# A change to a kernel

A Trainium2 kernel in raw Bass. Each change is traced through the code before it is run; then its result is given, and at the end why.

## The inputs

From the reference program:

~~~python
kernel_name = 'mk_conv_seq_d4_conv_nchw512_24daa1'
~~~

The reference program's inputs, by name, type and shape:

~~~text
x: float32 [2, 512, 32, 32]
L0_conv_bn1_g: float32 [512]
L0_conv_bn1_b: float32 [512]
L0_conv_bn2_g: float32 [512]
L0_conv_bn2_b: float32 [512]
L0_conv_qw: float32 [8, 64, 64]
L0_conv_kw: float32 [8, 64, 64]
L0_conv_vw: float32 [8, 64, 64]
L0_conv_out_w: float32 [512, 512]
L0_conv_out_b: float32 [512]
L0_conv_off_dw_w: float32 [64, 1, 6, 6]
L0_conv_off_dw_b: float32 [64]
L0_conv_off_pw_w: float32 [2, 64]
L0_conv_cpb_w1: float32 [2, 128]
L0_conv_cpb_b1: float32 [128]
L0_conv_cpb_w2: float32 [128, 128]
L0_conv_cpb_b2: float32 [128]
L0_conv_cpb_w3: float32 [128, 1]
L0_conv_cpb_b3: float32 [1]
L0_conv_mlp_w1: float32 [2048, 512]
L0_conv_mlp_b1: float32 [2048]
L0_conv_mlp_w2: float32 [512, 2048]
L0_conv_mlp_b2: float32 [512]
L1_conv_dw_w: float32 [256, 1, 3, 3]
L1_conv_dw_b: float32 [256]
L1_conv_pw_w: float32 [512, 256, 1, 1]
L1_conv_pw_b: float32 [512]
L1_conv_off_w: float32 [18, 512, 3, 3]
L1_conv_off_b: float32 [18]
L1_conv_dc_w: float32 [512, 512, 3, 3]
L1_conv_dc_b: float32 [512]
L1_conv_ln_g: float32 [512]
L1_conv_ln_b: float32 [512]
L1_conv_a_dw_w: float32 [256, 1, 3, 3]
L1_conv_a_dw_b: float32 [256]
L1_conv_a_pw_w: float32 [512, 256, 1, 1]
L1_conv_a_pw_b: float32 [512]
L2_conv_wq: float32 [64, 512]
L2_conv_bq: float32 [64]
L2_conv_wk: float32 [64, 512]
L2_conv_bk: float32 [64]
L2_conv_wv: float32 [512, 512]
L2_conv_bv: float32 [512]
L2_conv_gamma: float32 [1]
L3_conv_gn_scale: float32 [512]
L3_conv_gn_bias: float32 [512]
L3_conv_W_qkv: float32 [512, 1536]
L3_conv_b_qkv: float32 [1536]
L3_conv_W_out: float32 [512, 512]
L3_conv_b_out: float32 [512]
~~~

## The kernel

This version passes the check below. Parts that the changes do not touch are left out, as marked.

~~~python
from contextlib import ExitStack
import math
import numpy as np
import concourse.bass as bass
from concourse import mybir
F32 = mybir.dt.float32
F32R = mybir.dt.float32r
BF16 = mybir.dt.bfloat16
I32 = mybir.dt.int32
U32 = mybir.dt.uint32
ALU = mybir.AluOpType
ACT = mybir.ActivationFunctionType
AX = mybir.AxisListType
P = 128
B, C, H, W = 2, 512, 32, 32
HW = H * W
TOK = B * HW
CT = C // P
NF = 512
NT = TOK // NF
GROUPS, DH = 8, 64
# ... lines 22 to 28 left out
    def sb(self, name, shape, dt=F32, side=None):
        return self.stack.enter_context(self.nc.sbuf_tensor(f"{self.tag}_{name}", shape, dt, side=side))
    def ps(self, name, shape):
        return self.stack.enter_context(self.nc.psum_tensor(f"{self.tag}_{name}", shape, F32))
    def sem(self, name):
        sem = self.stack.enter_context(self.nc.semaphore(f"{self.tag}_{name}"))
        self.used.append(sem)
        return sem
# ... lines 37 to 45 left out
def layer0_sampling(nc, d, g):
    with ExitStack() as stack:
        s = Scope(nc, stack, "smp")
        Q, KBD, VBD, POS, PX, W1P = g["Q"], g["KBD"], g["VBD"], g["POS"], g["POSX"], g["W1P"]
        vec, ident = g["vec"], g["ident"]
        V = g["V"]
# ... lines 52 to 74 left out
        zeroed, s1_ready, xn_ready = s.sem("zeroed"), s.sem("s1_ready"), s.sem("xn_ready")
        q_mm, q_ready, qp_ready = s.sem("q_mm"), s.sem("q_ready"), s.sem("qp_ready")
        tap, gelu_done, pwb_ready, off_mm, tanh_done = (s.sem("tap"), s.sem("gelu_done"),
                                                        s.sem("pwb_ready"), s.sem("off_mm"), s.sem("tanh_done"))
# ... lines 79 to 173 left out
        def _(act):
# ... lines 175 to 183 left out
            act.activation(OFG.rearrange("p (a j) -> p a j", j=NJ),
                           OFF[:].rearrange("p (a y) x -> p a (y x)", y=9)[:, :, 0:NJ], ACT.Gelu,
                           bias=V("off_dw_b")).then_inc(gelu_done, 1)
# ... lines 187 to 329 left out
        POS, POSX, W1P, V = g["POS"], g["POSX"], g["W1P"], g["V"]
# ... lines 331 to 518 left out
def layer0_attention(nc, d, g):
    with ExitStack() as stack:
        s = Scope(nc, stack, "att")
        Q, KBD, VBD, AO, ident = g["Q"], g["KBD"], g["VBD"], g["AO"], g["ident"]
        NC = HW // P
# ... lines 524 to 526 left out
        AT = s.sb("at", [P, 2, HW])
# ... lines 528 to 538 left out
        def _(sp):
            for a in range(PAIRS):
                if a >= 3:
                    sp.wait_ge(sim_mm, a - 2)
                sp.dma_start(BS[:, a % 3, :], g["bias"].rearrange("(a p) n -> a p n", p=P)[a]).then_inc(bias_in[a % 3], 16)
# ... lines 544 to 584 left out
        def _(v):
            def shift(a):
# ... lines 587 to 589 left out
                v.tensor_reduce(MX[:, u, :], sim, AX.X, ALU.max).then_inc(maxed, 1)
# ... lines 591 to 595 left out
            def divide(a):
                u = a % 2
                v.wait_ge(exp_done, a + 1)
                v.tensor_reduce(SU[:, u, :], E[:, a % 3], AX.X, ALU.add).then_inc(summed, 1)
                v.wait_ge(summed, a + 1)
                v.reciprocal(SU[:, u, :], SU[:, u, :]).then_inc(inverted, 1)
# ... lines 602 to 611 left out
        def _(act):
# ... lines 613 to 615 left out
            def outputs(a):
                for n in range(2):
                    act.wait_ge(pv_mm, 2 * a + n + 1)
                    act.copy(af[:, a * HW + n * NF:a * HW + (n + 1) * NF], pv[:, n, :]).then_inc(out_ready, 1)
# ... lines 620 to 632 left out
def layer0_mlp(nc, d, g):
    with ExitStack() as stack:
        s = Scope(nc, stack, "mlp")
        X, AO, WO, W1, W2, V = g["X"], g["AO"], g["WO"], g["W1"], g["W2"], g["V"]
        HT = HID // P
        RING = 6
        TILES = CT + 2 * HT
# ... lines 640 to 645 left out
        py = s.ps("py", [P, CT, NF])
# ... lines 647 to 654 left out
        def weights(i):
            if i < CT:
                return WO[:, i, :]
            if i in firsts:
                m = firsts.index(i)
                return W1[:, :, m * P:(m + 1) * P]
            return W2[:, seconds.index(i), :]
# ... lines 662 to 665 left out
        def _(pe):
# ... lines 667 to 674 left out
            with pe.Fori(0, NT) as n:
                def split(i):
                    pe.wait_ge(w_a, n * TILES + i + 1)
                    pe.wait_ge(w_b, n * TILES + i + 1)
# ... lines 679 to 716 left out
        def _(act):
            act.sem_inc(hid_ready, 4)
            with act.Fori(0, NT) as n:
                col = bass.ds(n * NF, NF)
                def split(i):
                    free(i)
                    act.copy(like(WA, i), weights(i)).then_inc(w_a, 1)
# ... lines 724 to 736 left out
                for k in range(CT):
                    act.copy(AA[:, k, :], AO[:, k, col]).then_inc(ao_a, 1)
# ... lines 739 to 741 left out
                for m in range(CT):
                    act.wait_ge(xn_ready, n * CT + m + 1)
                    act.copy(XA[:, m, :], FULL[:, m % 2, :]).then_inc(xn_a, 1)
                for m in range(HT):
                    if CT + 2 * m + 2 < TILES:
# ... lines 747 to 749 left out
                    act.activation(FULL[:, m % 2, :], ph[:, m % 4, :], ACT.Gelu, bias=V("mlp_b1", m)).then_inc(hid_ready, 1)
                    if CT + 2 * m + 3 < TILES:
                        split(CT + 2 * m + 3)
        @block.gpsimd
        def _(pool):
            with pool.Fori(0, NT) as n:
                for i in range(TILES):
                    pool.wait_ge(w_a, n * TILES + i + 1)
                    pool.tensor_tensor(like(WB, i), weights(i), like(WA, i).bitcast(F32), ALU.subtract).then_inc(w_b, 1)
        @block.vector
        def _(v):
# ... lines 761 to 764 left out
            with v.Fori(0, NT) as n:
# ... lines 766 to 773 left out
                for m in range(CT):
                    v.wait_ge(proj_mm, n * CT + m + 1 + CT)
                    v.scalar_tensor_tensor(X[:, m, col], ph[:, m, :], V("out_b", m), X[:, m, col], ALU.add, ALU.add
# ... lines 777 to 780 left out
                    v.tensor_scalar(FULL[:, m % 2, :], X[:, m, col], s2[:, m:m + 1], V("bn2_b", m), ALU.mult, ALU.add
# ... lines 782 to 793 left out
                for m in range(CT):
                    v.scalar_tensor_tensor(X[:, m, col], py[:, m, :], V("mlp_b2", m), X[:, m, col], ALU.add, ALU.add
                                           ).then_inc(y_ready, 1)
def layer1(nc, d, g):
    with ExitStack() as stack:
        s = Scope(nc, stack, "dc")
        X, GATE, V, ident, WX = g["X"], g["GATE"], g["V"], g["ident"], g["X_AS_WEIGHTS"]
        HP = H + 4
        TAPS, K2 = 9, 2
        CHUNKS = HW // P
        S = NT * TAPS * 4
        SLOTS, GR, YR = 3, 4, 4
        def early(*tiles):
            with ExitStack() as room:
# ... lines 808 to 824 stand in the diff
        RS = s.sb("rs", [P, CT, B])
        OF = s.sb("of", [P, NF])
        OT = s.sb("ot", [P, NT, 18, 4])
        A = {n: s.sb(n, [P, S]) for n in ("py", "px", "fy", "fx", "gy", "gx")}
        IY = s.sb("iy", [P, 2, S], I32)
        GRID = s.sb("grid", [P, 3, S])
        IDX, WT = s.sb("idx", [P, 2, S], U32), s.sb("wt", [P, 4, S])
# ... lines 832 to 838 stand in the diff
        x_spill = nc.dram_tensor("x_spill", (P, CT * TOK), F32).ap()
        table = [[nc.dram_tensor(f"conv_out{u}{b}", (HP * HP, C), F32).ap() for b in range(B)] for u in range(SLOTS)]
        ORDER = [(tap, b) for tap in range(TAPS - 2) for b in range(B)] + [(tap, b) for b in range(B)
                                                                         for tap in range(TAPS - 2, TAPS)]
        TILES = len(ORDER) * CHUNKS
        PLACE = {o: i for i, o in enumerate(ORDER)}
# ... lines 845 to 850 stand in the diff
        off_mm, of_ready, oft_mm, ot_ready = s.sem("off_mm"), s.sem("of_ready"), s.sem("oft_mm"), s.sem("ot_ready")
        at, pooled, pool_dw, gate_mm, ga_ready, gsum, gate = (s.sem("at"), s.sem("pooled"), s.sem("pool_dw"),
                                                              s.sem("gate_mm"), s.sem("ga_ready"), s.sem("gsum"),
                                                              s.sem("gate"))
        borders, idx_ready = s.sem("borders"), s.sem("idx_ready")
        wh_ready, wl_ready = s.sem("wh_ready"), s.sem("wl_ready")
        y_mm, ys_ready = s.sem("y_mm"), s.sem("ys_ready")
# ... lines 858 to 864 stand in the diff
        block = s.block()
        HALVES = [(b, t) for b in range(B) for t in range(K2)]
        LAST = [(PLACE[TAPS - 1, n // 2]) * CHUNKS + (n % 2) * 4 + 4 for n in range(NT)]
        def tap_tiles(tap):
            return (max(PLACE[tap, b] for b in range(B)) + 1) * CHUNKS
        @block.sync
        def _(sp):
            sp.dma_start(PW[:], d["pw_wT"].rearrange("(k p) o -> p k o", p=P)).then_inc(in_a, 16)
            sp.dma_start(APW[:], d["a_pw_wT"].rearrange("(k p) o -> p k o", p=P)).then_inc(in_a, 16)
            sp.dma_start(x_spill, X[:].rearrange("p t n -> p (t n)")).then_inc(spilled, 16)
            sp.dma_start(GRID[:], d["sample_grid"]).then_inc(grid_in, 16)
            sp.dma_start(DCB[:], d["dc_b_rows"]).then_inc(dcb_in, 16)
            def weights(tap):
                if tap:
                    sp.wait_ge(wh_ready, tap)
# ... lines 880 to 886 stand in the diff
            gaps = H - 1
            for u in range(SLOTS):
                for b in range(B):
                    rows = table[u][b]
                    sp.dma_start(rows[0:edge, :], ZERO[0:edge, :]).then_inc(borders, 16)
                    sp.dma_start(rows[HP * HP - edge:, :], ZERO[0:edge, :]).then_inc(borders, 16)
# ... lines 893 to 899 stand in the diff
                pixels = table[tap % SLOTS][b].rearrange("(y x) c -> y x c", x=HP)
                for c in range(CHUNKS):
                    j = i * CHUNKS + c
# ... lines 903 to 909 stand in the diff
            sp.wait_ge(borders, 16 * 3 * SLOTS * B)
            sp.wait_ge(wr_in, 16 * TAPS)
# ... lines 912 to 918 stand in the diff
            def weights_low(tap):
                pool.wait_ge(wh_ready, tap + 1)
# ... lines 921 to 931 stand in the diff
            pool.wait_ge(borders, 16 * 3 * SLOTS * B)
            for i, (tap, b) in enumerate(ORDER):
                for r in range(YR):
                    pool.wait_ge(stored[r], 64 * (i + 1) * CHUNKS // YR)
                for c in range(CHUNKS):
                    u = i * CHUNKS + c
                    n, q = b * 2 + c // 4, c % 4
                    col = (n * TAPS + tap) * 4 + q
                    if u >= GR:
                        pool.wait_ge(sampled, u - GR + 1)
                    pool.nop(nofuse=True)
                    for y in range(2):
# ... lines 944 to 958 stand in the diff
                    for k in range(K2):
# ... lines 960 to 971 stand in the diff
                for tap in range(TAPS):
                    ky, kx = divmod(tap, 3)
                    for n in range(NT):
                        b, half = divmod(n, 2)
                        mm = pe.matmul(po[32 * n:32 * n + 32, :], OFW[:, k, tap, :],
                                       DP[:, k, b, 1 + ky + 16 * half:17 + ky + 16 * half, 1 + kx:1 + kx + W],
                                       start=(k == 0 and tap == 0), stop=(k == CT - 1 and tap == TAPS - 1))
            mm.then_inc(off_mm, 1)
            pe.wait_ge(of_ready, 1)
# ... lines 981 to 986 stand in the diff
                pe.wait_ge(wh_ready, tap + 1)
                pe.wait_ge(wl_ready, tap + 1)
                for c in range(CHUNKS):
                    j = i * CHUNKS + c
                    pixels = slice(b * HW + c * P, b * HW + (c + 1) * P)
                    if j >= CT:
                        pe.wait_ge(ys_ready, j - CT + 1)
                    for k in range(CT):
                        pe.matmul(py[:, j % CT, :], DH[:, k, pixels], WH[:, tap % 2, k, :], start=(k == 0), stop=False)
                        pe.matmul(py[:, j % CT, :], DH[:, k, pixels], WL[:, tap % 2, k, :], start=False, stop=False)
                        mm = pe.matmul(py[:, j % CT, :], DL[:, k, pixels], WH[:, tap % 2, k, :],
                                       start=False, stop=(k == CT - 1))
                    mm.then_inc(y_mm, 1)
            for n in range(NT):
                for q in range(4):
                    pe.wait_ge(normed, n * 4 + q + 1)
                    for m in range(CT):
                        if q == 0 and n:
# ... lines 1005 to 1027 stand in the diff
                    act.wait_ge(pw_mm, n * CT + m + 1)
# ... lines 1029 to 1057 stand in the diff
                                   bias=LN[:, n, q:q + 1]).then_inc(normed, 1)
            def gates(n):
                act.wait_ge(n_mm, n + 1)
                for m in range(CT):
                    if n:
                        act.wait_ge(x_ready, (n - 1) * CT + m + 1)
                    else:
                        act.wait_ge(wl_ready, TAPS)
                    act.activation(OUT[:, m, :], pn[:, m, :], ACT.Sigmoid, bias=V("ln_b", m), scale=V("ln_g", m)
                                   ).then_inc(sig, 1)
            for i, (tap, b) in enumerate(ORDER):
                for c in range(CHUNKS):
                    j = i * CHUNKS + c
                    act.wait_ge(y_mm, j + 1)
                    if j >= YR:
                        act.wait_ge(stored[j % YR], 64 * (j // YR))
# ... lines 1074 to 1085 stand in the diff
                    ky, kx = divmod(tap, 3)
                    src = XP[:, t * B + b, ky:ky + H, kx:kx + W]
                    if tap == 0:
                        v.tensor_scalar(o, src, V("dw_w", t * TAPS), V("dw_b", t), ALU.mult, ALU.add).then_inc(dw_step, 1)
# ... lines 1090 to 1116 stand in the diff
            for b in range(B):
                for m in range(CT):
                    v.wait_ge(dh_ready, b * CT + m + 1)
                    v.tensor_tensor(DL[:, m, b * HW:(b + 1) * HW].rearrange("p (h w) -> p h w", h=H),
# ... lines 1121 to 1132 stand in the diff
            for a, name in enumerate(("y", "x")):
                pos = A["p" + name][:].rearrange("p (m q) -> p m q", q=4)
                v.tensor_tensor(pos, OT[:].rearrange("p n o q -> p (n o) q")[:, a::2, :],
                                GRID[:, a, :].rearrange("p (m q) -> p m q", q=4), ALU.add).then_inc(at, 1)
            n = K2 * B + 2
            v.wait_ge(at, n)
            for name in "yx":
                v.tensor_scalar(A["p" + name][:], A["p" + name][:], -2.0, float(H), ALU.max, ALU.min).then_inc(at, 1)
            n += 2
            v.wait_ge(at, n)
            for a, name in enumerate("yx"):
                v.tensor_copy(IY[:, a, :], A["p" + name][:]).then_inc(at, 1)
            n += 2
            v.wait_ge(at, n)
            for a, name in enumerate("yx"):
                v.tensor_copy(A["f" + name][:], IY[:, a, :]).then_inc(at, 1)
            n += 2
            v.wait_ge(at, n)
            for name in "yx":
                v.tensor_tensor(A["g" + name][:], A["f" + name][:], A["p" + name][:], ALU.is_gt).then_inc(at, 1)
            n += 2
            v.wait_ge(at, n)
            for name in "yx":
                v.tensor_tensor(A["f" + name][:], A["f" + name][:], A["g" + name][:], ALU.subtract).then_inc(at, 1)
            n += 2
            v.wait_ge(at, n)
            for name in "yx":
                v.tensor_tensor(A["p" + name][:], A["p" + name][:], A["f" + name][:], ALU.subtract).then_inc(at, 1)
            v.scalar_tensor_tensor(A["fy"][:], A["fy"][:], float(HP), A["fx"][:], ALU.mult, ALU.add).then_inc(at, 1)
            n += 3
            v.wait_ge(at, n)
            v.tensor_tensor(A["fy"][:], A["fy"][:], GRID[:, 2, :], ALU.add).then_inc(at, 1)
            for name in "yx":
                v.tensor_scalar(A["g" + name][:], A["p" + name][:], -1.0, 1.0, ALU.mult, ALU.add).then_inc(at, 1)
            n += 3
            v.wait_ge(at, n)
            v.tensor_copy(IDX[:, 0, :], A["fy"][:]).then_inc(at, 1)
            v.tensor_scalar(IDX[:, 1, :], A["fy"][:], float(HP), None, ALU.add).then_inc(at, 1)
            n += 2
            v.wait_ge(at, n)
            v.sem_inc(idx_ready, 1)
            for k, (ny, nx) in enumerate((("gy", "gx"), ("gy", "px"), ("py", "gx"), ("py", "px"))):
# ... lines 1175 to 1180 stand in the diff
                col = (n * TAPS + tap) * 4 + q
                o = ACC[:, n * 4 + q, :]
                v.wait_ge(gathered[u % GR], 32 * (u // GR + 1))
                for k in range(4):
                    if k:
                        v.wait_ge(part, u * 3 + k)
# ... lines 1187 to 1230 stand in the diff
        X, V, ident = g["X"], g["V"], g["ident"]
        D, NC = DH, HW // P
        PARAM = 10.0
        WQ, WK = s.sb("wq", [P, CT, D]), s.sb("wk", [P, CT, D])
        WV = s.sb("wv", [P, CT, C])
        BK, BV = s.sb("bk", [P, D]), s.sb("bv", [D, C])
        KT = s.sb("kt", [P, B, NC, D])
        KM, KR = s.sb("km", [P, B, NC, D]), s.sb("kr", [P, B, NC, D])
        QT = s.sb("qt", [D, NT, NF])
        QM, QR = s.sb("qm", [D, NT, NF]), s.sb("qr", [D, NT, NF])
        XT = s.sb("xt", [P, B, NC, C])
        KX = s.sb("kx", [D, B, C])
        KXT = s.sb("kxt", [P, B, CT, D])
        KV = s.sb("kv", [D, B, C])
        KS = s.sb("ks", [D, B])
        KSB = s.sb("ksb", [D, B, D])
        RN = s.sb("rn", [D, NT, NF])
        QN = QM
        ONE = s.sb("one", [P, 1])
        pq, pk = s.ps("pq", [D, NF]), s.ps("pk", [P, NC, D])
        px, pa = s.ps("px", [P, 2, C]), s.ps("pa", [P, 2, NF])
        pkx, pks = s.ps("pkx", [D, C]), s.ps("pks", [D, NF])
        w_in, one, q_mm, q_raw, k_mm, k_raw = (s.sem("w_in"), s.sem("one"), s.sem("q_mm"), s.sem("q_raw"),
# ... lines 1254 to 1259 left out
        n_mm, rn_ready, qn_ready, at_mm, x_ready = (s.sem(n) for n in ("n_mm", "rn_ready", "qn_ready", "at_mm", "x_ready"))
# ... lines 1261 to 1273 left out
        def _(pe):
            def queries(n):
                if n:
                    pe.wait_ge(q_raw, n)
                for k in range(CT):
                    mm = pe.matmul(pq[:], WQ[:, k, :], X[:, k, n * NF:(n + 1) * NF], start=(k == 0), stop=(k == CT - 1))
                mm.then_inc(q_mm, 1)
            def keys(b):
                if b:
                    pe.wait_ge(k_raw, b)
                for c in range(NC):
                    at = b * HW + c * P
                    for k in range(CT):
                        mm = pe.matmul(pk[:, c, :], X[:, k, at:at + P], WK[:, k, :], start=(k == 0), stop=(k == CT - 1))
                mm.then_inc(k_mm, 1)
            def pixels(b):
                for c in range(NC):
# ... lines 1291 to 1293 left out
                    for k in range(CT):
                        mm = pe.transpose(px[:, i % 2, k * P:(k + 1) * P], X[:, k, b * HW + c * P:b * HW + (c + 1) * P],
# ... lines 1296 to 1318 left out
            def outputs(b):
                pe.wait_ge(ksb_ready, b + 1)
                for n in range(2 * b, 2 * b + 2):
                    pe.wait_ge(q_ready, n + 1)
                    if n >= 2:
                        pe.wait_ge(rn_ready, n - 1)
                    pe.matmul(norms[n % 2], KSB[:, b, :], QR[:, n, :], start=True, stop=True).then_inc(n_mm, 1)
                pe.wait_ge(kv_ready, b + 1)
                for n in range(2 * b, 2 * b + 2):
                    pe.wait_ge(qn_ready, n + 1)
                    for m in range(CT):
                        i = n * CT + m
                        if i >= 2:
                            pe.wait_ge(x_ready, i - 1)
                        pe.matmul(pa[:, i % 2, :], KV[:, b, m * P:(m + 1) * P], QN[:, n, :], start=True, stop=True
                                  ).then_inc(at_mm, 1)
            pe.wait_ge(w_in, 80)
            pe.wait_ge(one, 1)
# ... lines 1337 to 1348 left out
        def _(pool):
            pool.memset(ONE[:], 1.0).then_inc(one, 1)
# ... lines 1351 to 1354 left out
        def _(act):
            def keys(b):
                act.wait_ge(k_low, b + 1)
                act.activation(KM[:, b], KM[:, b], ACT.Exp, scale=PARAM).then_inc(k_exp, 1)
            def query_bias(n):
                act.wait_ge(q_mm, n + 1)
                act.activation(QT[:, n, :], pq[:], ACT.Identity, bias=V("bq")[0:D, :]).then_inc(q_raw, 1)
            def query_exp(n):
                act.wait_ge(q_low, n + 1)
                act.activation(QM[:, n, :], QM[:, n, :], ACT.Exp, scale=PARAM).then_inc(q_exp, 1)
            act.wait_ge(w_in, 80)
            for b in range(B):
                keys(b)
                query_bias(2 * b)
                for c in range(0, NC, 2):
                    i = b * NC + c
                    act.wait_ge(xt_mm, i + 1)
                    act.copy(XT[:, b, c, :], px[:, 0, :]).then_inc(xt_a, 1)
                query_bias(2 * b + 1)
                act.wait_ge(kx_mm, b + 1)
                act.copy(KX[:, b, :], pkx[:]).then_inc(kx_ready, 1)
                act.wait_ge(kxt_mm, b + 1)
                act.copy(KXT[:, b], px[:, 0, 0:CT * D].rearrange("p (k o) -> p k o", k=CT)).then_inc(kxt_ready, 1)
# ... lines 1378 to 1380 left out
        def _(v):
            def outputs(b):
                for n in range(2 * b, 2 * b + 2):
                    v.wait_ge(n_mm, n + 1)
                    v.reciprocal(RN[:, n, :], norms[n % 2]).then_inc(rn_ready, 1)
                    v.wait_ge(rn_ready, n + 1)
                    v.wait_ge(q_ready, n + 1)
                    v.tensor_tensor(QN[:, n, :], QR[:, n, :], RN[:, n, :], ALU.mult).then_inc(qn_ready, 1)
                for n in range(2 * b, 2 * b + 2):
                    for m in range(CT):
                        o = X[:, m, n * NF:(n + 1) * NF]
                        v.wait_ge(at_mm, n * CT + m + 1)
                        v.scalar_tensor_tensor(o, pa[:, (n * CT + m) % 2, :], V("gamma"), o, ALU.mult, ALU.add
                                               ).then_inc(x_ready, 1)
# ... lines 1395 to 1427 left out
def layer3_front(nc, d, g):
    with ExitStack() as stack:
        s = Scope(nc, stack, "gn")
        X, V = g["X"], g["V"]
        qk_parts, v_heads = g["qk_parts"], g["v_heads"]
        NC, HEADS, RING = HW // P, C // DH, 4
        HN = s.sb("hn", [P, CT, TOK])
        WQK, WV, BV, AVG = g["W_QK"], g["W_V"], g["B_V"], g["GROUP_AVG"]
        ST = s.sb("st", [P, CT, NT, 6])
        MV, GM = s.sb("mv", [P, CT, B, 2]), s.sb("gm", [P, CT, B, 2])
        DV, RS, SH = s.sb("dv", [P, CT, B]), s.sb("rs", [P, CT, B]), s.sb("sh", [P, CT, B])
        R1, R2 = s.sb("r1", [P, RING, NF], F32R), s.sb("r2", [P, RING, NF], F32R)
        VE = s.sb("ve", [P, RING, C])
        pg = s.ps("pg", [P, 2, NF])
        pq = s.ps("pq", [P, RING, NF])
        pv = s.ps("pv", [P, 2, C])
        stats, mv_ready, avg_mm, step = (s.sem(n) for n in ("stats", "mv_ready", "avg_mm", "step"))
        std, hn_a, hn_v, qk_mm, r1_ready, r2_ready = (s.sem(n) for n in ("std", "hn_a", "hn_v", "qk_mm", "r1_ready", "r2_ready"))
# ... lines 1446 to 1449 left out
        CHUNKS = B * NC
        PER = 2 * CT // RING
        @block.sync
        def _(sp):
            sp.dma_start(g["x_dram"], X[:].rearrange("p t n -> p (t n)")).then_inc(x_out, 16)
# ... lines 1455 to 1470 left out
            for r in range(RING):
                sp.wait_ge(v_out[r], 16 * CHUNKS // RING)
                sp.wait_ge(part_out[r], 32 * NT * PER + 16)
# ... lines 1474 to 1498 left out
        def _(act):
            act.wait_ge(step, 4)
            act.activation(RS[:], DV[:], ACT.Sqrt, bias=V("eps6")).then_inc(std, 1)
            act.wait_ge(step, 8)
            for b in range(B):
                for m in range(2, CT):
                    act.activation(HN[:, m, b * HW:(b + 1) * HW], X[:, m, b * HW:(b + 1) * HW], ACT.Identity,
                                   bias=SH[:, m, b:b + 1], scale=RS[:, m, b:b + 1]).then_inc(hn_a, 1)
            with act.Fori(0, NT) as n:
                for m in range(2 * CT):
                    act.wait_ge(qk_mm, n * 2 * CT + m + 1)
                    act.wait_ge(part_out[m % RING], n * 32 * PER + 32 * (m // RING) + 16)
                    act.activation(R1[:, m % RING, :], pq[:, m % RING, :], ACT.Identity, bias=V("b_qk", m)).then_inc(r1_ready, 1)
        @block.vector
        def _(v):
            for m in range(CT):
                for n in range(NT):
                    v.bn_stats(ST[:, m, n, :], X[:, m, n * NF:(n + 1) * NF]).then_inc(stats, 1)
            v.wait_ge(stats, CT * NT)
            for m in range(CT):
                for b in range(B):
                    v.bn_aggr(MV[:, m, b, :], ST[:, m, b * 2:b * 2 + 2, :].rearrange("p a q -> p (a q)")).then_inc(mv_ready, 1)
            v.wait_ge(avg_mm, 1)
            v.tensor_copy(GM[:], pg[:, 0, 0:CT * B * 2].rearrange("p (m b q) -> p m b q", m=CT, b=B)).then_inc(step, 1)
            v.wait_ge(step, 1)
            v.tensor_tensor(DV[:], MV[:, :, :, 0], GM[:, :, :, 0], ALU.subtract).then_inc(step, 1)
# ... lines 1525 to 1529 left out
            v.wait_ge(std, 1)
# ... lines 1531 to 1553 left out
def layer3_attention(nc, d, g):
    with ExitStack() as stack:
        s = Scope(nc, stack, "sa")
        AO, ident = g["AO"], g["ident"]
        qk_parts, v_heads = g["qk_parts"], g["v_heads"]
        af = AO[:].rearrange("p t n -> p (t n)")
        NC = HW // P
        STEPS = 2 * NC
        UNITS = 2 * NC
        SLOTS = 3
# ... lines 1564 to 1571 left out
        ACC = s.sb("acc", [P, 2, 2, NF])
        MX = s.sb("mx", [P, UNITS])
        MM = s.sb("mm", [P, 2, UNITS], F32R)
        MT = s.sb("mt", [2 * UNITS, 2, P], F32R)
        RC = s.sb("rc", [P, NF])
        ONE, ZERO = s.sb("one", [P, DH]), s.sb("zero", [2, HW])
# ... lines 1578 to 1581 left out
        ones_set, rows_set, zeroed = s.sem("ones_set"), s.sem("rows_set"), s.sem("zeroed")
# ... lines 1583 to 1594 left out
        PIECES = 4
        PW = NF // PIECES
# ... lines 1597 to 1673 left out
        def _(pe):
            def first_pass(pair, n):
                u, c = divmod(n, NC)
                j, cols, out = pair % SLOTS, slice(c * P, (c + 1) * P), bank(pair, n)
# ... lines 1678 to 1689 left out
            def second_pass(pair, u, c):
                half, k = divmod(c, NC)
                j, keys, cols = pair % SLOTS, slice(k * P, (k + 1) * P), slice(half * NF, (half + 1) * NF)
# ... lines 1693 to 1769 left out
        def _(v):
# ... lines 1771 to 1790 left out
            def invert(pair, half, piece):
                h = pair * 2 + half
                cols = slice(piece * PW, (piece + 1) * PW)
# ... lines 1794 to 1798 left out
            def scale(pair, half):
                h = pair * 2 + half
                at = pair * HW + half * NF
# ... lines 1802 to 1824 left out
def layer3_project(nc, d, g, out):
    with ExitStack() as stack:
        s = Scope(nc, stack, "op")
        X, AO, V = g["X"], g["AO"], g["V"]
        WO = g["W_OUT"]
        py = s.ps("py", [P, 2 * CT, NF])
        y_mm, x_ready, stored = s.sem("y_mm"), s.sem("x_ready"), s.sem("stored")
# ... lines 1832 to 1866 left out
        self.at, self.n, self.tile = {}, 0, None
    def add(self, name, width):
        self.at[name] = self.n
# ... lines 1870 to 1885 left out
def shape_columns():
    f = np.float32
    p = np.arange(P)
    group, half, axis, term = p // 32, (p // 16) % 2, (p // 8) % 2, p % 8
# ... lines 1890 to 1893 left out
    one = ((term >= 6) & ~((axis == 1) & (term == 7))).astype(f)
    wp = np.where((axis == 1) & (term == 6), 2, wp)
    cols = [(-(p % W)).astype(f)[:, None],
# ... lines 1897 to 1906 left out
    return np.concatenate(cols, axis=1).astype(f)
def sample_grid():
    n, tap, q = (a.reshape(1, -1) for a in np.meshgrid(np.arange(NT), np.arange(9), np.arange(4), indexing="ij"))
# ... lines 1910 to 1952 left out
        g["ident"] = s.sb("ident", [P, P])
        with ExitStack() as room:
            g["X_AS_WEIGHTS"] = Scope(nc, room, "net").sb("conv_w", [P, 2, 2, CT, C], F32R)
        g["X"] = s.sb("x", [P, CT, TOK])
# ... lines 1957 to 1989 left out
            g["GATE"] = a.sb("gate", [P, CT, B])
# ... lines 1991 to 2030 left out
~~~

## The check

Each version is built for the chip and then run in the instruction-level simulator with its race detector on. The run must end, and the outputs must be finite and agree with the reference within bounds. A version can fail by a data race, a semaphore race, a deadlock, NaN or inf, wrong values, a read of memory that it has not written, or a refusal by the build. The simulator fills memory that was never written with NaN and refuses most reads of bytes that still belong to an earlier tile. The race detector takes semaphore waits and drains, with what follows from them, as order. Queue order serves between TensorE's matmuls and transposes, except in the row-tile case below; on another engine it does not order a compute instruction's write after an earlier compute instruction's read, whatever the distance. It also counts as data races, when nothing orders them, two engines on one PSUM bank and 32-partition quadrant, reads included; two matmuls from different row tiles of one tiling mode into one bank and quadrant; and two Pool instructions in which different Q7 cores both read or both write the same 16 partitions, the cores being counted from each operand's start partition. A wait on an engine's compute instruction covers its earlier compute instructions. Most reads of SBUF or PSUM bytes last written under another tensor's name are refused, padding included.

## Change 1, to the kernel above

~~~diff
--- before.py
+++ after.py
@@ -808,17 +808,17 @@
                 t = Scope(nc, room, "dc")
                 return [t.sb(*tile) for tile in tiles]
         PW, APW, junk = early(("pw", [P, K2, C]), ("apw", [P, K2, C]), ("junk", [P, HW]))
-        (DF,) = early(("whole", [P, CT, TOK]))
         DH = s.sb("dh", [P, CT, TOK], F32R)
         (DW,) = early(("dw", [P, K2, TOK]))
         DL = s.sb("dl", [P, CT, TOK], F32R)
         (DP,) = early(("dp", [P, CT, B, HP, HP]))
         ACC, YS = s.sb("acc", [P, B * CHUNKS, C]), s.sb("ys", [P, YR, C])
         s.sb("dp_rest", [P, CT * B * HP * HP - (B * CHUNKS + YR) * C])
-        XP, OFW = early(("xp", [P, K2 * B, H + 2, W + 2]), ("ofw", [P, CT, TAPS, 32]))
+        XP, OFW, DG = early(("xp", [P, K2 * B, H + 2, W + 2]), ("ofw", [P, CT, TAPS, 32]), ("dg", [P, TAPS, P]))
         G = s.sb("g", [P, GR, 2, 2 * C])
         (WR,) = early(("wr", [P, CT, C]))
         OUT = s.sb("out", [P, CT, NF])
+        ONE, LJ = s.sb("one", [P, P], F32R), s.sb("lj", [P, C])
         WH, WL = WX[:, 0], WX[:, 1]
         ST = s.sb("st", [P, CT, NT, 6])
         MV = s.sb("mv", [P, CT, B, 2])
@@ -832,7 +832,7 @@
         POOLED = s.sb("pooled", [P, K2, B, 2])
         GA = s.sb("ga", [P, CT, B, 2])
         ZERO, DCB = s.sb("zero", [P, C]), s.sb("dcb", [P, C])
-        LS, LM, LR, LN = (s.sb("ls", [P, 2, 6]), s.sb("lm", [P, NT, 4, 2]), s.sb("lr", [P, NT, 4]), s.sb("ln", [P, NT, 4]))
+        LM, LR, LN = (s.sb("lm", [P, NT, 4, 2]), s.sb("lr", [P, NT, 4]), s.sb("ln", [P, NT, 4]))
         py = s.ps("py4", [P, CT, NF])
         pn = s.ps("pn", [P, CT, NF])
         po, pg, pt = pn[:, 0, :], pn[:, 1, :], pn[:, 2, :]
@@ -845,6 +845,8 @@
         in_a, w_in, grid_in, dcb_in = s.sem("in_a"), s.sem("w_in"), s.sem("grid_in"), s.sem("dcb_in")
         spilled, wr_in = s.sem("spilled"), s.sem("wr_in")
         zeroed, xp_ready, dw_step = s.sem("zeroed"), s.sem("xp_ready"), s.sem("dw_step")
+        edged, dg_ready, dw_mm, dw_ready, one_ready = (s.sem("edged"), s.sem("dg_ready"), s.sem("dw_mm"), s.sem("dw_ready"),
+                                                       s.sem("one_ready"))
         pw_mm, d_raw, stats, mean_var = s.sem("pw_mm"), s.sem("d_raw"), s.sem("stats"), s.sem("mean_var")
         std, rstd, d_ready, dh_ready, dl_ready = (s.sem("std"), s.sem("rstd"), s.sem("d_ready"), s.sem("dh_ready"),
                                                   s.sem("dl_ready"))
@@ -858,7 +860,7 @@
         stored = [s.sem(f"stored{r}") for r in range(YR)]
         gathered = [s.sem(f"gathered{r}") for r in range(GR)]
         part, sampled = s.sem("part"), s.sem("sampled")
-        l_stats, l_mv, l_std, l_rstd, l_shift, normed = (s.sem("l_stats"), s.sem("l_mv"), s.sem("l_std"), s.sem("l_rstd"),
+        l_mean, l_var, l_std, l_rstd, l_shift, normed = (s.sem("l_mean"), s.sem("l_var"), s.sem("l_std"), s.sem("l_rstd"),
                                                          s.sem("l_shift"), s.sem("normed"))
         n_mm, sig, d_whole, gated, x_back, x_ready = (s.sem("n_mm"), s.sem("sig"), s.sem("d_whole"), s.sem("gated"),
                                                       s.sem("x_back"), s.sem("x_ready"))
@@ -880,7 +882,7 @@
                     sp.wait_ge(wl_ready, tap)
                 sp.dma_start(WR[:], d["dc_wT"].rearrange("t (k p) o -> t p k o", p=P)[tap]).then_inc(wr_in, 16)
             weights(0)
-            sp.wait_ge(zeroed, 4)
+            sp.wait_ge(zeroed, 3)
             for k in range(CT):
                 sp.dma_start(OFW[:, k, :, 0:18], d["off_wT"].rearrange("t (k p) o -> k p t o", p=P)[k]).then_inc(w_in, 16)
             edge = 2 * HP + 2
@@ -893,7 +895,6 @@
                     middle = rows[edge + W:edge + W + gaps * HP, :].rearrange("(y x) c -> y x c", x=HP)[:, 0:4, :]
                     sp.dma_start(middle, ZERO[0:gaps, :].unsqueeze(1).broadcast_to([gaps, 4, C])).then_inc(borders, 16)
             weights(1)
-            weights(2)
             for i, (tap, b) in enumerate(ORDER):
                 if tap >= SLOTS:
                     sp.wait_ge(sampled, (PLACE[tap - SLOTS, b] + 1) * CHUNKS)
@@ -903,7 +904,7 @@
                     sp.wait_ge(ys_ready, j + 1)
                     for y in range(4):
                         sp.dma_start(pixels[2 + c * 4 + y, 2:2 + W, :], YS[y * W:(y + 1) * W, j % YR, :]).then_inc(stored[j % YR], 16)
-                    if b == 0 and c == 0 and 0 < tap < TAPS - 2:
+                    if b == (tap == 0) and c == 0 and tap < TAPS - 2:
                         weights(tap + 2)
             sp.wait_ge(y_mm, TILES)
             sp.dma_start(X[:].rearrange("p t n -> p (t n)"), x_spill).then_inc(x_back, 16)
@@ -912,7 +913,8 @@
             sp.wait_ge(x_back, 16)
         @block.gpsimd
         def _(pool):
-            pool.memset(XP[:], 0.0).then_inc(zeroed, 1)
+            pool.memset(XP[:, :, 0:H + 2:H + 1, :], 0.0).then_inc(edged, 1)
+            pool.memset(XP[:, :, 1:H + 1, 0:W + 2:W + 1], 0.0).then_inc(edged, 1)
             pool.memset(DP[:], 0.0).then_inc(zeroed, 1)
             pool.memset(OFW[:], 0.0).then_inc(zeroed, 1)
             pool.memset(ZERO[:], 0.0).then_inc(zeroed, 1)
@@ -921,11 +923,6 @@
                 if tap >= 2:
                     pool.wait_ge(y_mm, tap_tiles(tap - 2))
                 pool.tensor_tensor(WL[:, tap % 2], WR[:], WH[:, tap % 2].bitcast(F32), ALU.subtract).then_inc(wl_ready, 1)
-            def whole(b, c):
-                m, cols = c % 4, slice(b * HW + c // 4 * NF, b * HW + (c // 4 + 1) * NF)
-                pool.wait_ge(y_mm, (PLACE[TAPS - 1, b] + 1) * CHUNKS)
-                pool.tensor_tensor(DF[:, m, cols], DH[:, m, cols].bitcast(F32), DL[:, m, cols].bitcast(F32), ALU.add
-                                   ).then_inc(d_whole, 1)
             weights_low(0)
             weights_low(1)
             pool.wait_ge(idx_ready, 1)
@@ -944,15 +941,24 @@
                         pool.indirect_dma_start(out=G[:, u % GR, y, :], out_offset=None, in_=table[tap % SLOTS][b],
                                                 in_offset=bass.IndirectOffsetOnAxis(ap=IDX[:, y, col:col + 1], axis=0)
                                                 ).then_inc(gathered[u % GR], 16)
-                    if i >= len(ORDER) - 2:
-                        whole(i - len(ORDER) + 2, c)
                 if b == 0 and tap + 2 < TAPS:
                     weights_low(tap + 2)
         @block.tensor
         def _(pe):
+            pe.wait_ge(xp_ready, B * K2)
+            pe.wait_ge(edged, 2)
+            pe.wait_ge(dg_ready, TAPS)
+            for half in range(2):
+                for tap in range(TAPS):
+                    ky, kx = divmod(tap, 3)
+                    mm = pe.matmul(pn[:, half, :], DG[:, tap, :], XP[:, B * K2 - 1, ky + 16 * half:ky + 16 * half + 16, kx:kx + W],
+                                   start=(tap == 0), stop=(tap == TAPS - 1))
+                mm.then_inc(dw_mm, 1)
             pe.wait_ge(in_a, 32)
             for n in range(NT):
-                pe.wait_ge(dw_step, TAPS * K2 * (n // 2 + 1))
+                pe.wait_ge(dw_step, TAPS * (K2 if n < 2 else K2 + 1))
+                if n == 2:
+                    pe.wait_ge(dw_ready, 2)
                 for m in range(CT):
                     if n:
                         pe.wait_ge(d_raw, (n - 1) * CT + m + 1)
@@ -960,12 +966,6 @@
                         mm = pe.matmul(py[:, m, :], PW[:, k, m * P:(m + 1) * P], DW[:, k, n * NF:(n + 1) * NF],
                                        start=(k == 0), stop=(k == K2 - 1))
                     mm.then_inc(pw_mm, 1)
-            pe.wait_ge(pool_dw, K2)
-            for m in range(CT):
-                for k in range(K2):
-                    mm = pe.matmul(pg[:, m * 4:m * 4 + 4], APW[:, k, m * P:(m + 1) * P],
-                                   POOLED[:, k, :, :].rearrange("p b q -> p (b q)"), start=(k == 0), stop=(k == K2 - 1))
-            mm.then_inc(gate_mm, 1)
             pe.wait_ge(w_in, 16 * CT)
             pe.wait_ge(d_ready, CT * B)
             for k in range(CT):
@@ -981,6 +981,12 @@
             for q in range(4):
                 mm = pe.transpose(pt[:, q * P:(q + 1) * P], OF[:, q * P:(q + 1) * P], ident[:])
             mm.then_inc(oft_mm, 1)
+            pe.wait_ge(pool_dw, K2)
+            for m in range(CT):
+                for k in range(K2):
+                    mm = pe.matmul(pg[:, m * 4:m * 4 + 4], APW[:, k, m * P:(m + 1) * P],
+                                   POOLED[:, k, :, :].rearrange("p b q -> p (b q)"), start=(k == 0), stop=(k == K2 - 1))
+            mm.then_inc(gate_mm, 1)
             pe.wait_ge(dh_ready, CT * B)
             pe.wait_ge(dl_ready, CT * B)
             for i, (tap, b) in enumerate(ORDER):
@@ -1005,23 +1011,41 @@
                             pe.wait_ge(sig, (n - 1) * CT + m + 1)
                         mm = pe.transpose(pn[:, m, q * P:(q + 1) * P], ACC[:, n * 4 + q, m * P:(m + 1) * P], ident[:])
                 mm.then_inc(n_mm, 1)
+                cols = slice(n * NF, (n + 1) * NF)
+                if n == 0:
+                    pe.wait_ge(ys_ready, TILES)
+                    pe.wait_ge(one_ready, 1)
+                for m in range(CT):
+                    if n:
+                        pe.wait_ge(gated, (n - 1) * CT + m + 1)
+                    pe.matmul(py[:, m, :], ONE[:], DH[:, m, cols], start=True, stop=False)
+                    pe.matmul(py[:, m, :], ONE[:], DL[:, m, cols], start=False, stop=True).then_inc(d_whole, 1)
         @block.scalar
         def _(act):
-            act.wait_ge(zeroed, 1)
             for b, t in HALVES:
                 act.copy(XP[:, t * B + b, 1:H + 1, 1:W + 1], X[:, t, b * HW:(b + 1) * HW].rearrange("p (h w) -> p h w", h=H)
                          ).then_inc(xp_ready, 1)
+            for tap in range(TAPS):
+                act.activation(DG[:, tap, :], ident[:], ACT.Copy, scale=V("dw_w", TAPS + tap)).then_inc(dg_ready, 1)
+            act.copy(ONE[:], ident[:]).then_inc(one_ready, 1)
             for k in range(K2):
                 for b in range(B):
                     act.activation(junk[:], X[:, K2 + k, b * HW:(b + 1) * HW], ACT.Copy, scale=1.0 / HW,
                                    accum_out=POOLED[:, k, b, 1:2]).then_inc(pooled, 1)
                     act.wait_ge(pooled, k * B + b + 1)
-            act.wait_ge(zeroed, 3)
+            for half in range(2):
+                act.wait_ge(dw_mm, half + 1)
+                act.activation(DW[:, 1, HW + half * NF:HW + (half + 1) * NF], pn[:, half, :], ACT.Identity, bias=V("dw_b", 1)
+                               ).then_inc(dw_ready, 1)
+            act.wait_ge(zeroed, 1)
             def weights_high(tap):
                 act.wait_ge(wr_in, 16 * (tap + 1))
                 if tap >= 2:
                     act.wait_ge(y_mm, tap_tiles(tap - 2))
                 act.copy(WH[:, tap % 2], WR[:]).then_inc(wh_ready, 1)
+            def deviation(b):
+                act.wait_ge(mean_var, (b + 1) * CT)
+                act.activation(RS[:, :, b], MV[:, :, b, 1], ACT.Sqrt, bias=V("eps5")).then_inc(std, 1)
             for n in range(NT):
                 b, half = divmod(n, 2)
                 for m in range(CT):
@@ -1029,29 +1053,34 @@
                     act.activation(DP[:, m, b, 2 + 16 * half:18 + 16 * half, 2:2 + W],
                                    py[:, m, :].rearrange("p (h w) -> p h w", w=W), ACT.Identity, bias=V("pw_b", m)
                                    ).then_inc(d_raw, 1)
-            act.wait_ge(spilled, 16)
-            act.wait_ge(at, K2 * B)
-            weights_high(0)
-            act.wait_ge(mean_var, CT * B)
-            act.activation(RS[:], MV[:, :, :, 1], ACT.Sqrt, bias=V("eps5")).then_inc(std, 1)
-            act.wait_ge(gate_mm, 1)
+                    if n == 2 and m == 1:
+                        deviation(0)
+            deviation(1)
             for b in range(B):
                 for m in range(CT):
                     act.wait_ge(d_ready, b * CT + m + 1)
                     act.copy(DH[:, m, b * HW:(b + 1) * HW].rearrange("p (h w) -> p h w", h=H),
                              DP[:, m, b, 2:2 + H, 2:2 + W]).then_inc(dh_ready, 1)
-            weights_high(1)
+            act.wait_ge(spilled, 16)
+            act.wait_ge(at, K2 * B)
+            weights_high(0)
             act.wait_ge(off_mm, 1)
             act.activation(OF[:], po, ACT.Identity, bias=V("off_b")).then_inc(of_ready, 1)
             act.wait_ge(oft_mm, 1)
             for q in range(4):
                 act.copy(OT[:, :, :, q], pt[:, q * P:(q + 1) * P].rearrange("p (n o) -> p n o", o=32)[:, :, 0:18]
                          ).then_inc(ot_ready, 1)
-            act.wait_ge(gsum, 2)
-            act.activation(GATE[:], GA[:, :, :, 0], ACT.Sigmoid).then_inc(gate, 1)
+            weights_high(1)
+            def moments(n, q):
+                i = n * 4 + q
+                act.wait_ge(sampled, LAST[n] - 3 + q)
+                act.activation(LJ[:], ACC[:, i, :], ACT.Copy, scale=-1.0 / C, accum_out=LM[:, n, q, 0:1]).then_inc(l_mean, 1)
+                act.wait_ge(l_mean, i + 1)
+                act.activation(LJ[:], ACC[:, i, :], ACT.Square, bias=LM[:, n, q, 0:1], accum_out=LM[:, n, q, 1:2]
+                               ).then_inc(l_var, 1)
+                act.wait_ge(l_var, i + 1)
             def deviations(n):
-                act.wait_ge(l_mv, n * 4 + 4)
-                act.activation(LR[:, n, :], LM[:, n, :, 1], ACT.Sqrt, bias=V("eps5")).then_inc(l_std, 1)
+                act.activation(LR[:, n, :], LM[:, n, :, 1], ACT.Sqrt, scale=1.0 / C, bias=V("eps5")).then_inc(l_std, 1)
                 act.wait_ge(l_shift, n + 1)
                 for q in range(4):
                     act.activation(ACC[:, n * 4 + q, :], ACC[:, n * 4 + q, :], ACT.Identity, scale=LR[:, n, q:q + 1],
@@ -1074,12 +1103,21 @@
                     act.copy(YS[:, j % YR, :], py[:, j % CT, :]).then_inc(ys_ready, 1)
                 if b == 1 and tap + 2 < TAPS:
                     weights_high(tap + 2)
+                if i == 0:
+                    act.wait_ge(gsum, 1)
+                    act.activation(GATE[:], GA[:, :, :, 0], ACT.Sigmoid).then_inc(gate, 1)
             for n in range(NT):
+                for q in range(4) if n < NT - 1 else range(2, 4):
+                    moments(n, q)
                 deviations(n)
+                if n == NT - 2:
+                    moments(NT - 1, 0)
+                    moments(NT - 1, 1)
                 gates(n)
         @block.vector
         def _(v):
-            for i, (b, t) in enumerate(HALVES):
+            v.wait_ge(edged, 2)
+            for i, (b, t) in enumerate(HALVES[:-1]):
                 v.wait_ge(xp_ready, i + 1)
                 o = DW[:, t, b * HW:(b + 1) * HW].rearrange("p (h w) -> p h w", h=H)
                 for tap in range(TAPS):
@@ -1090,27 +1128,18 @@
                     else:
                         v.wait_ge(dw_step, i * TAPS + tap)
                         v.scalar_tensor_tensor(o, src, V("dw_w", t * TAPS + tap), o, ALU.mult, ALU.add).then_inc(dw_step, 1)
-            for k in range(K2):
-                for b in range(B):
-                    v.tensor_reduce(POOLED[:, k, b, 0:1], X[:, K2 + k, b * HW:(b + 1) * HW], AX.X, ALU.max).then_inc(at, 1)
-            v.wait_ge(at, K2 * B)
-            v.wait_ge(pooled, K2 * B)
-            for k in range(K2):
-                v.tensor_scalar(POOLED[:, k], POOLED[:, k], V("a_dw_w", k * TAPS + 4), V("a_dw_b", k), ALU.mult, ALU.add
-                                ).then_inc(pool_dw, 1)
-            for i in range(NT):
-                b, half = divmod(i, 2)
+            for b in range(B):
+                for half in range(2):
+                    for m in range(CT):
+                        v.wait_ge(d_raw, (b * 2 + half) * CT + m + 1)
+                        v.bn_stats(ST[:, m, b * 2 + half, :], DP[:, m, b, 2 + 16 * half:18 + 16 * half, 2:2 + W]
+                                   ).then_inc(stats, 1)
+                v.wait_ge(stats, (b + 1) * 2 * CT)
                 for m in range(CT):
-                    v.wait_ge(d_raw, i * CT + m + 1)
-                    v.bn_stats(ST[:, m, i, :], DP[:, m, b, 2 + 16 * half:18 + 16 * half, 2:2 + W]).then_inc(stats, 1)
-            v.wait_ge(stats, NT * CT)
-            for m in range(CT):
-                for b in range(B):
                     v.bn_aggr(MV[:, m, b, :], ST[:, m, b * 2:b * 2 + 2, :].rearrange("p a q -> p (a q)")).then_inc(mean_var, 1)
-            v.wait_ge(std, 1)
-            v.reciprocal(RS[:], RS[:]).then_inc(rstd, 1)
-            v.wait_ge(rstd, 1)
-            for b in range(B):
+                v.wait_ge(std, b + 1)
+                v.reciprocal(RS[:, :, b], RS[:, :, b]).then_inc(rstd, 1)
+                v.wait_ge(rstd, b + 1)
                 for m in range(CT):
                     o = DP[:, m, b, 2:2 + H, 2:2 + W]
                     v.tensor_scalar(o, o, MV[:, m, b, 0:1], RS[:, m, b:b + 1], ALU.subtract, ALU.mult).then_inc(d_ready, 1)
@@ -1121,12 +1150,14 @@
                                     DP[:, m, b, 2:2 + H, 2:2 + W],
                                     DH[:, m, b * HW:(b + 1) * HW].rearrange("p (h w) -> p h w", h=H).bitcast(F32),
                                     ALU.subtract).then_inc(dl_ready, 1)
-            v.wait_ge(gate_mm, 1)
-            for m in range(CT):
-                v.tensor_scalar(GA[:, m].rearrange("p b q -> p (b q)"), pg[:, m * 4:m * 4 + 4], V("a_pw_b", m), None, ALU.add
-                                ).then_inc(ga_ready, 1)
-            v.wait_ge(ga_ready, CT)
-            v.tensor_tensor(GA[:, :, :, 0], GA[:, :, :, 0], GA[:, :, :, 1], ALU.add).then_inc(gsum, 2)
+            for k in range(K2):
+                for b in range(B):
+                    v.tensor_reduce(POOLED[:, k, b, 0:1], X[:, K2 + k, b * HW:(b + 1) * HW], AX.X, ALU.max).then_inc(at, 1)
+            v.wait_ge(at, K2 * B)
+            v.wait_ge(pooled, K2 * B)
+            for k in range(K2):
+                v.tensor_scalar(POOLED[:, k], POOLED[:, k], V("a_dw_w", k * TAPS + 4), V("a_dw_b", k), ALU.mult, ALU.add
+                                ).then_inc(pool_dw, 1)
             v.wait_ge(ot_ready, 4)
             v.wait_ge(grid_in, 16)
             n = 0
@@ -1175,6 +1206,12 @@
                 v.tensor_tensor(WT[:, k, :], A[ny][:], A[nx][:], ALU.mult).then_inc(at, 1)
             n += 4
             v.wait_ge(at, n)
+            v.wait_ge(gate_mm, 1)
+            for m in range(CT):
+                v.tensor_scalar(GA[:, m].rearrange("p b q -> p (b q)"), pg[:, m * 4:m * 4 + 4], V("a_pw_b", m), None, ALU.add
+                                ).then_inc(ga_ready, 1)
+            v.wait_ge(ga_ready, CT)
+            v.tensor_tensor(GA[:, :, :, 0], GA[:, :, :, 0], GA[:, :, :, 1], ALU.add).then_inc(gsum, 1)
             v.wait_ge(dcb_in, 16)
             def sample(u, tap, b, c):
                 n, q = b * 2 + c // 4, c % 4
@@ -1187,44 +1224,48 @@
                     v.scalar_tensor_tensor(o, G[:, u % GR, k // 2, (k % 2) * C:(k % 2 + 1) * C], WT[:, k, col:col + 1],
                                            DCB[:] if tap == 0 and k == 0 else o, ALU.mult, ALU.add
                                            ).then_inc(part if k < 3 else sampled, 1)
-            def moments(u, n, q):
-                i = n * 4 + q
-                v.wait_ge(sampled, u + 1)
-                v.bn_stats(LS[:, i % 2, :], ACC[:, i, :]).then_inc(l_stats, 1)
-                v.wait_ge(l_stats, i + 1)
-                v.bn_aggr(LM[:, n, q, :], LS[:, i % 2, :]).then_inc(l_mv, 1)
             def shifts(n):
                 v.wait_ge(l_std, n + 1)
                 v.reciprocal(LR[:, n, :], LR[:, n, :]).then_inc(l_rstd, 1)
                 v.wait_ge(l_rstd, n + 1)
-                v.scalar_tensor_tensor(LN[:, n, :], LM[:, n, :, 0], -1.0, LR[:, n, :], ALU.mult, ALU.mult).then_inc(l_shift, 1)
-            def outputs(n):
-                if n == 0:
+                v.tensor_tensor(LN[:, n, :], LM[:, n, :, 0], LR[:, n, :], ALU.mult).then_inc(l_shift, 1)
+            def gated_part(n, m):
+                v.wait_ge(sig, n * CT + m + 1)
+                v.wait_ge(d_whole, n * CT + m + 1)
+                v.tensor_tensor(OUT[:, m, :], OUT[:, m, :], py[:, m, :], ALU.mult).then_inc(gated, 1)
+            def output(n, m):
+                cols = slice(n * NF, (n + 1) * NF)
+                if n == 0 and m == 0:
                     v.wait_ge(x_back, 16)
                     v.wait_ge(gate, 1)
-                for m in range(CT):
-                    cols = slice(n * NF, (n + 1) * NF)
-                    v.wait_ge(sig, n * CT + m + 1)
-                    v.wait_ge(d_whole, n * CT + m + 1)
-                    v.tensor_tensor(OUT[:, m, :], OUT[:, m, :], DF[:, m, cols], ALU.mult).then_inc(gated, 1)
-                for m in range(CT):
-                    cols = slice(n * NF, (n + 1) * NF)
-                    v.wait_ge(gated, n * CT + m + 1)
-                    v.scalar_tensor_tensor(X[:, m, cols], OUT[:, m, :], GATE[:, m, n // 2:n // 2 + 1], X[:, m, cols],
-                                           ALU.add, ALU.mult).then_inc(x_ready, 1)
+                v.wait_ge(gated, n * CT + m + 1)
+                v.scalar_tensor_tensor(X[:, m, cols], OUT[:, m, :], GATE[:, m, n // 2:n // 2 + 1], X[:, m, cols],
+                                       ALU.add, ALU.mult).then_inc(x_ready, 1)
             for i, (tap, b) in enumerate(ORDER):
                 for c in range(CHUNKS):
-                    u = i * CHUNKS + c
-                    sample(u, tap, b, c)
-                    if tap == TAPS - 1:
-                        moments(u, b * 2 + c // 4, c % 4)
-                        if c % 4 == 3:
-                            shifts(b * 2 + c // 4)
-                if i == len(ORDER) - 2:
-                    outputs(0)
-                    outputs(1)
-            outputs(2)
-            outputs(3)
+                    sample(i * CHUNKS + c, tap, b, c)
+                    if (i, c) == (len(ORDER) - 3, 6):
+                        shifts(0)
+                    elif (i, c) == (len(ORDER) - 2, 2):
+                        shifts(1)
+                    elif (i, c) == (len(ORDER) - 1, 5):
+                        shifts(2)
+                    if i == len(ORDER) - 2:
+                        (gated_part if c % 2 == 0 else output)(0, c // 2)
+                    elif i == len(ORDER) - 1:
+                        if c < CT:
+                            gated_part(1, c)
+                        if 0 < c <= CT:
+                            output(1, c - 1)
+            for m in range(CT):
+                gated_part(2, m)
+            for m in range(CT):
+                output(2, m)
+            shifts(3)
+            for m in range(CT):
+                gated_part(3, m)
+            for m in range(CT):
+                output(3, m)
 def layer2(nc, d, g):
     with ExitStack() as stack:
         s = Scope(nc, stack, "lin")
~~~

### Trace

1. Hunks in order.
- Allocation: DF goes; DG joins the early group with XP and OFW; ONE (F32R) and LJ are new; LS goes.
- Semaphores: edged, dg_ready, dw_mm, dw_ready, one_ready are new; l_mean and l_var replace l_stats and l_mv.
- SP: `zeroed` wait 4 to 3; `weights(2)` moves into the loop.
- Pool: XP memset becomes two border memsets; `whole` goes.
- PE: diagonal matmuls into pn banks 0 and 1; gate matmuls move behind the transposes; identity matmuls into py feed d_whole.
- ACT: DG, ONE, DW evacuation, per-batch deviation, weights_high reordered, moments moved here.
- DVE: three depthwise halves, per-batch statistics, tail interleaved with sampling.

2. zeroed. Increments are now DP, OFW, ZERO, three in all. `sp.wait_ge(zeroed, 3)` covers OFW and ZERO. `act.wait_ge(zeroed, 1)` names the DP memset, before the d_raw writes. Counts agree.

3. XP borders. Rows `0:34:33` are 0 and 33; rows 1..32 get columns 0 and 33. ACT writes the interior 1..32. The three regions are disjoint, and both memsets start at partition 0, so each core keeps its own partitions. DVE and PE wait for `edged, 2`. All 34×34 elements are written.

4. Depthwise split. HALVES is (0,0),(0,1),(1,0),(1,1). The last has XP index 1·2+1 = 3 = `B*K2-1` and weights `TAPS+tap`, matching DG. DVE gives 27 dw_step increments; PE waits 18 for n<2 and 27 after, plus `dw_ready, 2` at n=2. On ACT the dw_ready activations precede the d_raw loop and need only dw_mm, so there is no cycle. Banks 0 and 1 are read by ACT before po and pg are written: d_ready follows d_raw, a later ACT instruction.

5. Space and aliasing of DG. An early group begins where the next kept tensor begins. XP is 4·34·34·4 = 18496 B, OFW 4·9·32·4 = 4608 B, DG 9·128·4 = 4608 B, together 27712 B. G is 4·2·1024·4 = 32768 B, so the group stays inside G. Gathers follow idx_ready, after off_mm, after the DG matmuls. ONE and LJ add 2560 B; the total cannot be formed from the printed lines.

6. DH over PW, APW and junk. The group `PW, APW, junk` is 4096 B each, bytes 0..12288 from its start. DH is allocated next at the same start, as DF was. DH[:, m, b] occupies m·8192 + b·4096. So DH[:,0, b=0] covers PW, DH[:,0, b=1] covers bytes 4096..8192, which is APW, and DH[:,1, b=0] covers junk. The kernel relies on this overlay elsewhere: `dp_rest` pads ACC and YS to the size of DP.

7. Which wait guarded APW? The passing code had `act.wait_ge(gate_mm, 1)` directly before the DH copies, and the gate matmuls, the readers of APW, ran before the offset convolution. The change deletes that wait and moves the gate matmuls behind `oft_mm`.

8. Order after the change. ACT issues all eight DH copies, each `.then_inc(dh_ready, 1)`, then weights_high(0), then waits off_mm and writes OF with `of_ready`. PE waits `of_ready, 1`, transposes, waits `pool_dw`, and then runs `pe.matmul(pg[...], APW[:, k, m*P:(m+1)*P], POOLED...)`. A wait on an ACT instruction covers its earlier ones, so the copy b=1, m=0 into DH is ordered before the APW read on every schedule. DVE confirms it: pool_dw comes after the DL subtractions, which waited `dh_ready` up to 8. This is no race; the write and the read are ordered, in the harmful direction. The first gate matmul (m=0, k=0) reads APW bytes 0..512 of each partition, last written under the name `dc_dh`. The check refuses most reads of bytes last written under another tensor's name.

9. Does anything fail earlier? PW under DH[:,0,0]: the first DH copy follows on ACT the d_raw activations that waited pw_mm up to 16, so all PW reads are complete. junk under DH[:,1,0]: junk writes were waited through `pooled`. DW under DL: DW is 16384 B; DL writes wait dh_ready, after all pw matmuls. Those three overlays close.

10. Statistics per batch. deviation(0) is issued at n=2, m=1 and waits `mean_var, 4`; DVE needs d_raw up to 8, already issued. DVE waits `std, 1`, then normalises batch 0, then waits d_raw 9..16. deviation(1) waits mean_var 8, which DVE reaches without std 2. RS slices per b are disjoint. No cycle arises.

11. WH over X. weights_high(0) still waits `spilled` and `at, 4`; the max-reductions now come after the DL subtractions, which need dh_ready, issued earlier on ACT. WX also lies over X, whose ACT reads were waited through `pooled` and xp_ready. SP's `weights(1)` waits wh_ready 1 and wl_ready 1 and only delays the stores. The condition `b == (tap == 0)` loads tap 2 at (0,1), c=0, needing wh_ready 2 and wl_ready 2, both issued before the loops. Nine loads remain.

12. PSUM bank 1. The gate matmuls write pg while ACT reads pt in bank 2 and earlier po in bank 0; the banks differ. DVE reads pg after `gate_mm`.

13. Tail, briefly. ORDER ends (7,0),(8,0),(7,1),(8,1) at indices 14..17; `len-3` = 15 is (8,0). LAST[0] = 124, and moments(0,q) waits sampled 121..124. shifts(0) comes after u = 126 and waits l_std 1; ACT reaches moments only after all 144 ys copies, whose stores wait on `sampled` of earlier taps, at most (PLACE[5,1]+1)·8 = 96. That holds. For n=2, LAST = 140; shifts(2) follows u = 141, and ACT needs gates(1), which needs x_ready 1..4 from i=16. For deviations(3), ACT needs gates(2) first, needing x_ready 5..8 from i=17, c=1..4. No cycle shows. These instructions run after step 8 in any case.

14. Weighing. The build has little reason to refuse: growth is 2560 B, and the new operands are SBUF to PSUM matmuls and ACT activations mostly of kinds already in use. The fault of step 8 is certain on every schedule and comes before the tap loop: the gate matmul reads APW after DH has been written over it. The forecast is a refused read of bytes that belong to another tensor; were the read let through, the gate values would be wrong.

Verdict before the run: it reads memory that it has not written, or goes out of bounds (chance of passing: 3 in 100).

### Result

The version read memory that it had not written, or went out of bounds.

~~~text
RuntimeError: Attempt to read data for sbuf tensor dc_apw (id: 60) accessed memory that's potentially conflicting with
  - dc_dh (line 30, 
~~~

## Trying a fix

Step 8 of the trace found this fault. The `dc_apw` of the message is `APW`, read by the gate matmuls now behind `oft_mm`; `dc_dh` is `DH`, whose first-batch-to-second copies already lie on it. The message is cut after "line 30". Moving `APW` under `G` keeps the late gate work.

~~~diff
--- before.py
+++ after.py
@@ -808,5 +808,5 @@
                 t = Scope(nc, room, "dc")
                 return [t.sb(*tile) for tile in tiles]
-        PW, APW, junk = early(("pw", [P, K2, C]), ("apw", [P, K2, C]), ("junk", [P, HW]))
+        PW, junk = early(("pw", [P, K2, C]), ("junk", [P, HW]))
         DH = s.sb("dh", [P, CT, TOK], F32R)
         (DW,) = early(("dw", [P, K2, TOK]))
@@ -815,5 +815,6 @@
         ACC, YS = s.sb("acc", [P, B * CHUNKS, C]), s.sb("ys", [P, YR, C])
         s.sb("dp_rest", [P, CT * B * HP * HP - (B * CHUNKS + YR) * C])
-        XP, OFW, DG = early(("xp", [P, K2 * B, H + 2, W + 2]), ("ofw", [P, CT, TAPS, 32]), ("dg", [P, TAPS, P]))
+        XP, OFW, DG, APW = early(("xp", [P, K2 * B, H + 2, W + 2]), ("ofw", [P, CT, TAPS, 32]), ("dg", [P, TAPS, P]),
+                                 ("apw", [P, K2, C]))
         G = s.sb("g", [P, GR, 2, 2 * C])
         (WR,) = early(("wr", [P, CT, C]))
~~~

The early group under `G` grows from 27712 to 31808 bytes, below the 32768 of `G`, so the group stays inside `G`. The first gather waits for `stored`, hence for `ys_ready` and `y_mm`, which follow the gate matmuls on the tensor engine. `junk` slides onto the second batch of `DH[:, 0]`, but its writes are waited for through `pooled`. The main risk is a fault in the reordered tail that the refused read hid. Chance of passing: 82 in 100.

The patched version passed the check.

The run confirms that `APW` behind `DG` is clear of `DH`; the patched version was not run on a chip. The patch cures the fault and adds no wait, so the late gate work stays. "first-batch-to-second copies" is wrong: one copy, b=1 and m=0, lies on the old `APW`. What the move gives up is slack under `G`, now 960 B. A kept `APW` would be another place, at 4096 B more of a total not printed.

## Why change 1 failed

The deciding rule is the check's: most reads of bytes last written under another tensor's name are refused, the gate matmul's read of `APW` among them. Before the change, `act.wait_ge(gate_mm, 1)` ahead of the copies kept the overlay legal, because every gate read was complete by then.

By the code a chip would be harmed too: the matmul would take normalised activations as weights and GATE would be wrong (not run).

The trace in hindsight. Steps 6 to 8 decided it, and they hold. One figure is off: the growth of 2560 B in step 14 leaves out the 48 B of LS that the change removes, so the net is 2512 B before any padding. Steps 5, 6 and 9 rested on the allocator reusing freed space, with part of Scope left out; the message confirms that for one overlay. The space total, left open in step 5, is settled: the patched version built and ran. It leaves the tail untouched, so the finding of step 13 that no cycle shows holds in the simulator. The trace named no second fault, and none showed.

To carry over. When a change moves a reader later, moves a writer earlier or removes a wait in a kernel that overlays freed tiles, work out the byte range of each tile read and check that no write to those bytes under another tensor's name can come between the tile's own last write and the read.
